# A change to a kernel

A Trainium2 kernel in Tile for eight cores. Each change is traced through the code before it is run; then its result is given, and at the end why.

## The inputs

From the reference program:

~~~python
kernel_name = 'mk_conv_seq_d2_conv_nchw128_84f03d'
~~~

The reference program's inputs, by name, type and shape, before any split over the cores:

~~~text
x: bfloat16 [4, 128, 64, 64]
L0_conv_norm_w: bfloat16 [128]
L0_conv_norm_b: bfloat16 [128]
L0_conv_qkv_w: bfloat16 [384, 128]
L0_conv_qkv_b: bfloat16 [384]
L0_conv_proj_w: bfloat16 [128, 128]
L0_conv_proj_b: bfloat16 [128]
L1_conv_w1: bfloat16 [128, 128, 3, 3]
L1_conv_alpha1: bfloat16 [1]
L1_conv_gamma1: bfloat16 [128]
L1_conv_beta1: bfloat16 [128]
L1_conv_w2: bfloat16 [128, 128, 3, 3]
L1_conv_alpha2: bfloat16 [1]
L1_conv_gamma2: bfloat16 [128]
L1_conv_beta2: bfloat16 [128]
~~~

## The kernel

This version passes the check below.

~~~python
import contextlib
import numpy as np
import concourse.bass as bass
from concourse import mybir
from concourse.kernels.custom_comms.operand import get_peer_info
from concourse.libnrt import PhysicalAddress, logical_to_physical_core_id
F32 = mybir.dt.float32
BF16 = mybir.dt.bfloat16
ACTF = mybir.ActivationFunctionType
ALU = mybir.AluOpType
NCHUNK = 4
CH = 512
NKB = 32
DV = 3072
EPS = 1e-5
SC = 32.0 ** -0.5
SAFE = 33.5
KIF = 22
GROUPS8 = [list(range(8))]
def input_shard_spec():
    return {"x": (("core_a", "core_b"), None, None, None)}
def _consts(nc):
    p = np.arange(128)
    ident = np.eye(128, dtype=np.float32)
    grp = (p[:, None] // 16 == p[None, :] // 16).astype(np.float32) / 16.0
    sel = np.zeros((128, 3), np.float32)
    for r in range(8):
        sel[2 * r, 0] = -0.125
        sel[2 * r + 1, 1] = 0.125
        sel[2 * r, 2] = 0.125
    head = (p[:, None] // 32 == np.arange(4)[None, :]).astype(np.float32)
    allc = np.concatenate([ident, grp, sel, head], axis=1)
    return nc.inline_tensor(allc, name="const_pack")
def kernel(tc, ins, outs):
    nc = tc.nc
    x = ins["x"]
    out = outs[0]
    V, S, T, G = nc.vector, nc.scalar, nc.tensor, nc.gpsimd
    const_d = _consts(nc)
    mk_d = nc.inline_tensor(np.tile(np.array([[0.0, 1.0], [1.0, 0.0]], np.float32)[:, None, :], (1, 128, 1)), name="mk_tab")
    pid = nc.sync.partition_id()
    half_sp = pid % 2
    with (
        tc.sbuf_pool(name="persist", bufs=1) as pp,
        tc.sbuf_pool(name="work", bufs=2) as wp,
        tc.sbuf_pool(name="pexp", bufs=5) as ep,
        tc.psum_pool(name="ps", bufs=1) as ps,
    ):
        PE, POOL = mybir.EngineType.PE, mybir.EngineType.Pool
        xt = pp.tile([128, 4096], BF16, name="xt")
        xo = pp.tile([128, 2048], BF16, name="xo")
        xf = x[0].rearrange("c h w -> c (h w)")
        cpk = pp.tile([128, 263], F32, name="cpk")
        wqkv = pp.tile([128, 3, 128], BF16, name="wqkv")
        wproj = pp.tile([128, 128], BF16, name="wproj")
        vr = pp.tile([16, 128], BF16, name="vr")
        alr = pp.tile([1, 2], BF16, name="alr")
        mk = pp.tile([128, 2], F32, name="mk")
        w1r = pp.tile([128, 1152], BF16, name="w1r")
        w2r = pp.tile([128, 1152], BF16, name="w2r")
        def row(r, ap, eng=nc.gpsimd):
            eng.dma_start(out=vr[r : r + 1, :], in_=ap.rearrange("(o c) -> o c", o=1))
        for i in range(4):
            nc.sync.dma_start(out=xt[:, i * 1024 : (i + 1) * 1024], in_=xf[:, i * 1024 : (i + 1) * 1024])
        nc.sync.dma_start(out=cpk[:], in_=const_d[:, :])
        nc.sync.dma_start(out=wqkv[:], in_=ins["L0_conv_qkv_w"].rearrange("(t o) c -> o t c", t=3))
        row(0, ins["L0_conv_norm_w"])
        row(1, ins["L0_conv_norm_b"])
        nc.gpsimd.dma_start(out=vr[2:5, :], in_=ins["L0_conv_qkv_b"].rearrange("(t c) -> t c", t=3))
        xs = x[0, :, bass.ds(half_sp * 32, 32), :].rearrange("c h w -> c (h w)")
        nc.sync.dma_start(out=xo[:], in_=xs)
        row(5, ins["L0_conv_proj_b"])
        row(6, ins["L1_conv_gamma1"])
        row(7, ins["L1_conv_beta1"])
        row(8, ins["L1_conv_gamma2"])
        row(9, ins["L1_conv_beta2"])
        nc.gpsimd.dma_start(out=alr[:, 0:1], in_=ins["L1_conv_alpha1"].rearrange("(a o) -> a o", o=1))
        nc.gpsimd.dma_start(out=alr[:, 1:2], in_=ins["L1_conv_alpha2"].rearrange("(a o) -> a o", o=1))
        nc.sync.dma_start(out=wproj[:], in_=ins["L0_conv_proj_w"][:, :])
        nc.sync.dma_start(out=w1r[:], in_=ins["L1_conv_w1"].rearrange("o i a b -> o (i a b)"))
        nc.sync.dma_start(out=w2r[:], in_=ins["L1_conv_w2"].rearrange("o i a b -> o (i a b)"))
        nc.sync.dma_start(out=mk[:], in_=mk_d[bass.ds(half_sp, 1), :, :].rearrange("a p f -> (a p) f"))
        pidv = nc.vector.partition_id()
        partner = (pidv // 2) * 2 + (1 - pidv % 2)
        identf = cpk[:, 0:128]
        grpf = cpk[:, 128:256]
        sel = cpk[0:16, 256:259]
        warm = pp.tile([1, 2], F32, name="warm")
        V.memset(warm[:], 0.0)
        S.preload_act_table_set("natural_log_exp_and_others")
        S.activation(out=warm[:, 1:2], in_=warm[:, 0:1], func=ACTF.Exp)
        ones = pp.tile([128, 32], BF16, name="ones")
        V.memset(ones[:], 1.0)
        onesr = pp.tile([1, 128], BF16, name="onesr")
        V.memset(onesr[:], 1.0)
        wdat = pp.tile([128, 512], BF16, name="wdat")
        V.memset(wdat[:], 0.0)
        grp_one = pp.tile([4, 1], F32, name="grp_one")
        V.memset(grp_one[:], 1.0)
        headb = pp.tile([128, 4], BF16, name="headb")
        ident = pp.tile([128, 128], BF16, name="ident")
        S.copy(out=ident[:], in_=identf)
        V.tensor_copy(out=headb[:], in_=cpk[:, 259:263])
        def psa(nm="sa"):
            return ps.tile([128, 2048], F32, name=nm, tag="sa")
        def psb(nm="sb"):
            return ps.tile([128, 1024], F32, name=nm, tag="sb")
        def misc(nm="misc"):
            return ps.tile([128, 512], F32, name=nm, tag="misc")
        st = pp.tile([128, 6, 6], F32, name="st")
        mea = pp.tile([128, 2], F32, name="mea")
        meb = pp.tile([128, 2], F32, name="meb")
        junk = pp.tile([128, 1024], BF16, name="junk")
        for i, s0 in enumerate((0, 512, 1024, 2560, 3072, 3584)):
            V.bn_stats(out=st[:, i, :], in_=xt[:, s0 : s0 + 512])
        S.activation(out=junk[:], in_=xt[:, 1536:2560], func=ACTF.Copy, scale=1.0 / 4096.0, accum_out=meb[:, 0:1])
        S.activation(out=junk[:], in_=xt[:, 1536:2560], func=ACTF.Square, scale=1.0 / 64.0, accum_out=meb[:, 1:2])
        V.bn_aggr(out=mea[:], in_=st[:].rearrange("p a b -> p (a b)"))
        V.scalar_tensor_tensor(out=mea[:, 1:2], in0=mea[:, 0:1], scalar=mea[:, 0:1], in1=mea[:, 1:2], op0=ALU.mult, op1=ALU.add)
        me = pp.tile([128, 2], F32, name="me")
        V.scalar_tensor_tensor(out=me[:], in0=mea[:], scalar=DV / 4096.0, in1=meb[:], op0=ALU.mult, op1=ALU.add)
        wU = pp.tile([128, 384], BF16, name="wU")
        wS = pp.tile([128, 384], BF16, name="wS")
        wpT = pp.tile([128, 128], BF16, name="wpT")
        vf = pp.tile([128, 10], F32, name="vf")
        alf = pp.tile([128, 2], F32, name="alf")
        kT = [pp.tile([128, 4096], BF16, name=f"kT{p}") for p in range(2)]
        qT = [pp.tile([128, 2048], BF16, name=f"qT{p}") for p in range(2)]
        va = pp.tile([128, NKB, 128], BF16, name="va")
        qbias = pp.tile([128, 1], F32, name="qbias")
        gs = pp.tile([128, 2], F32, name="gs")
        gBb = pp.tile([128, 1], BF16, name="gBb")
        xpad = pp.tile([128, 68, 66], BF16, name="xpad")
        h1 = pp.tile([128, 34, 66], BF16, name="h1")
        cw = [pp.tile([128, 9, 128], BF16, name=f"cw{j}") for j in range(2)]
        qbs = [pp.tile([128, 1152], BF16, name=f"wqb{j}") for j in range(2)]
        qfs = [pp.tile([128, 1152], F32, name=f"wq{j}") for j in range(2)]
        pb = pp.tile([128, 1], F32, name="pb")
        bnp = pp.tile([128, 2, 4], F32, name="bnp")
        bst = [pp.tile([128, 6, 6], F32, name=f"bst{j}") for j in range(2)]
        y1 = [pp.tile([128, 512], F32, name=f"y1_{j}") for j in range(3)]
        ye = pp.tile([128, 256], F32, name="ye")
        halo_s = pp.tile([128, 256], BF16, name="halo_s")
        halo_r = pp.tile([128, 8, 256], BF16, name="halo_r")
        pieces = ((0, 256), (256, 512), (512, 1024), (1024, 2048))
        gat = [pp.tile([128, 8, q1 - q0], BF16, name=f"gat{k}") for k, (q0, q1) in enumerate(pieces)]
        def rsqrt(dst, src):
            S.activation(out=dst, in_=src, func=ACTF.Ln)
            S.activation(out=dst, in_=dst, func=ACTF.Exp, scale=-0.5)
        region = contextlib.ExitStack()
        region.enter_context(tc.manual_schedule(engines={PE, POOL}))
        if True:
            def keep_warm(bank, n, w=512):
                for _ in range(n):
                    T.matmul(bank[:, 0:w], lhsT=wdat[:, 0:128], rhs=wdat[:, 0:w], start=True, stop=True)
            wb = psa("warmup")
            keep_warm(wb, 20)
            mt = ps.tile([128, 1024], BF16, name="mt", tag="misc")
            for t in range(3):
                T.transpose(mt[:, t * 128 : (t + 1) * 128], wqkv[:, t, :], ident[:])
            S.copy(out=wU[:], in_=mt[:, 0:384])
            mv5 = ps.tile([128, 1024], BF16, name="mv5", tag="sb")
            T.transpose(mv5[:, 0:5], vr[0:5, :], ident[0:5, 0:5])
            V.tensor_copy(out=vf[:, 0:5], in_=mv5[:, 0:5])
            gst = ps.tile([128, 512], F32, name="gst", tag="acc")
            T.matmul(gst[:, 0:2], lhsT=grpf, rhs=me[:], start=True, stop=True)
            keep_warm(wb, 7)
            V.tensor_copy(out=gs[:], in_=gst[:, 0:2])
            nvg = pp.tile([128, 6], F32, name="nvg")
            V.scalar_tensor_tensor(out=nvg[:, 0:1], in0=gs[:, 0:1], scalar=gs[:, 0:1], in1=gs[:, 1:2], op0=ALU.mult, op1=ALU.subtract)
            V.tensor_scalar(out=nvg[:, 1:2], in0=nvg[:, 0:1], scalar1=-1.0, scalar2=0.0, op0=ALU.mult, op1=ALU.max)
            V.tensor_scalar_add(out=nvg[:, 2:3], in0=nvg[:, 1:2], scalar1=EPS)
            rsqrt(nvg[:, 3:4], nvg[:, 2:3])
            V.tensor_scalar_mul(out=nvg[:, 4:5], in0=nvg[:, 3:4], scalar1=vf[:, 0:1])
            V.tensor_scalar_mul(out=wS[:, 128:256], in0=wU[:, 128:256], scalar1=nvg[:, 4:5])
            V.tensor_scalar_mul(out=wS[:, 0:128], in0=wU[:, 0:128], scalar1=nvg[:, 4:5])
            V.scalar_tensor_tensor(out=nvg[:, 0:1], in0=gs[:, 0:1], scalar=nvg[:, 4:5], in1=vf[:, 1:2], op0=ALU.mult, op1=ALU.subtract)
            V.tensor_scalar_mul(out=gBb[:], in0=nvg[:, 0:1], scalar1=-1.0)
            V.tensor_scalar_mul(out=wS[:, 256:384], in0=wU[:, 256:384], scalar1=nvg[:, 4:5])
            flat = [t_[:].rearrange("p a b -> p (a b)") for t_ in gat]
            sqk, pslow, ptr, sqq = flat[3][:, 0:4096], flat[3][:, 4096:8192], flat[2], flat[1]
            G.memset(xpad[:, 0:36, :], 0.0)
            G.memset(h1[:], 0.0)
            def even_odd(t_, i, o, n=2):
                return t_[:, i * 512 : (i + 1) * 512].rearrange("p (a o k) -> p a o k", a=2, o=2)[:, :, o, :]
            def square(dst, src, i):
                cols = slice(i * 512, (i + 1) * 512)
                G.tensor_mul(out=dst[:, cols], in0=src[:, cols], in1=src[:, cols])
            flag = pp.tile([1, 1], mybir.dt.int32, name="flag")
            def guard():
                m = misc()
                for b in range(48):
                    src = sqk[:, b * 128 : (b + 1) * 128] if b < 32 else sqq[:, (b - 32) * 128 : (b - 31) * 128]
                    T.matmul(m[:, 4 * b : 4 * b + 4], lhsT=src, rhs=headb[:], start=True, stop=True)
                    if b % 16 == 15:
                        yield
                mxn = pp.tile([128, 8], F32, name="mxn")
                V.tensor_reduce(out=mxn[:, 0:4], in_=m[:, 0:128].rearrange("p (b h) -> p h b", h=4), axis=mybir.AxisListType.X, op=ALU.max)
                V.tensor_reduce(out=mxn[:, 4:8], in_=m[:, 128:192].rearrange("p (b h) -> p h b", h=4), axis=mybir.AxisListType.X, op=ALU.max)
                yield "evac"
                m = misc()
                for j in range(2):
                    T.transpose(m[0:4, j * 128 : (j + 1) * 128], mxn[:, 4 * j : 4 * j + 4], identf)
                kq = pp.tile([4, 4], F32, name="kq")
                V.tensor_reduce(out=kq[:, 0:2], in_=m[0:4, 0:256].rearrange("p (j t) -> p j t", j=2), axis=mybir.AxisListType.X, op=ALU.max)
                V.tensor_mul(out=kq[:, 2:3], in0=kq[:, 0:1], in1=kq[:, 1:2])
                V.tensor_scalar(out=kq[:, 3:4], in0=kq[:, 2:3], scalar1=(SAFE / SC) ** 2, scalar2=0.0, op0=ALU.is_le, op1=ALU.add)
                yield "evac"
                m = misc()
                T.matmul(m[0:1, 0:1], lhsT=kq[:, 3:4], rhs=grp_one[:], start=True, stop=True)
                V.tensor_scalar(out=flag[:], in0=m[0:1, 0:1], scalar1=3.5, scalar2=0.0, op0=ALU.is_ge, op1=ALU.add)
                yield "evac"
            def make_k(i):
                m = misc()
                T.matmul(m[:], lhsT=wS[:, 128:256], rhs=xt[:, i * 512 : (i + 1) * 512], start=True, stop=True)
                V.tensor_copy(out=kT[0][:, i * 512 : (i + 1) * 512], in_=m[:])
                V.tensor_copy(out=even_odd(kT[1][64:128], i, 1), in_=even_odd(kT[0][0:64], i, 1))
                V.tensor_copy(out=even_odd(kT[1][0:64], i, 0), in_=even_odd(kT[0][64:128], i, 0))
                square(sqk, kT[0], i)
                yield
            def make_q(i, tile=None):
                m = misc() if tile is None else tile
                cols = slice(i * 512, (i + 1) * 512)
                T.matmul(m[:, 0:512], lhsT=wS[:, 0:128], rhs=xo[:, cols], start=True, stop=True)
                V.tensor_scalar_add(out=qT[0][:, cols], in0=m[:, 0:512], scalar1=qbias[:])
                V.tensor_copy(out=qT[1][64:128, cols], in_=qT[0][0:64, cols])
                V.tensor_copy(out=qT[1][0:64, cols], in_=qT[0][64:128, cols])
                square(sqq, qT[0], i)
                yield
            def make_v(i):
                m = misc()
                for j in range(4):
                    kb = 4 * i + j
                    T.matmul(m[:, j * 128 : (j + 1) * 128], lhsT=xt[:, kb * 128 : (kb + 1) * 128], rhs=wS[:, 256:384], start=True, stop=True)
                V.tensor_copy(out=va[:, 4 * i : 4 * i + 4, :], in_=m[:].rearrange("p (a b) -> p a b", a=4))
                yield
            def quant():
                m = misc()
                T.matmul(m[:, 0:2], lhsT=onesr[:], rhs=alr[:], start=True, stop=True)
                V.tensor_copy(out=alf[:], in_=m[:, 0:2])
                V.reciprocal(out=bnp[:, :, 0], in_=alf[:])
                neg = pp.tile([128, 2], F32, name="neg")
                V.tensor_scalar_mul(out=neg[:], in0=bnp[:, :, 0], scalar1=-1.0)
                V.tensor_max(out=neg[:], in0=neg[:], in1=bnp[:, :, 0])
                V.tensor_mul(out=bnp[:, :, 1], in0=neg[:], in1=alf[:])
                V.tensor_mul(out=neg[:], in0=neg[:], in1=neg[:])
                V.tensor_scalar_mul(out=bnp[:, :, 2], in0=neg[:], scalar1=64.0 * EPS)
                for j in range(2):
                    wr = (w1r, w2r)[j]
                    q = qfs[j]
                    E = G
                    E.tensor_scalar(out=q[:], in0=wr[:], scalar1=bnp[:, j, 0:1], scalar2=3.0, op0=ALU.mult, op1=ALU.min)
                    E.tensor_scalar(out=q[:], in0=q[:], scalar1=-4.0, scalar2=3072.0, op0=ALU.max, op1=ALU.add)
                    E.tensor_scalar(out=q[:], in0=q[:], scalar1=-3072.0, scalar2=12582912.0, op0=ALU.add, op1=ALU.add)
                    E.tensor_scalar(out=qbs[j][:], in0=q[:], scalar1=-12582912.0, scalar2=0.0, op0=ALU.add, op1=ALU.add)
                yield "evac"
            def params():
                m = ps.tile([128, 1024], BF16, name="mt", tag="misc")
                T.transpose(m[:, 0:128], wproj[:], ident[:])
                T.transpose(m[:, 128:138], vr[0:10, :], ident[0:10, 0:10])
                V.tensor_copy(out=wpT[:], in_=m[:, 0:128])
                V.tensor_copy(out=vf[:, 5:10], in_=m[:, 133:138])
                yield "evac"
                m = misc()
                T.matmul(m[:, 0:1], lhsT=wU[:, 256:384], rhs=gBb[:], start=True, stop=True)
                vb = pp.tile([128, 1], BF16, name="vb")
                V.tensor_add(out=vb[:], in0=m[:, 0:1], in1=vf[:, 4:5])
                yield "evac"
                m = misc()
                T.matmul(m[:, 0:1], lhsT=wpT[:], rhs=vb[:], start=True, stop=True)
                V.tensor_add(out=pb[:], in0=m[:, 0:1], in1=vf[:, 5:6])
                for j in range(2):
                    V.scalar_tensor_tensor(out=bnp[:, j, 3:4], in0=bnp[:, j, 1:2], scalar=8.0, in1=vf[:, 6 + 2 * j : 7 + 2 * j], op0=ALU.mult, op1=ALU.mult)
                yield
            def conv_tr(j, taps):
                m = ps.tile([128, 1024], BF16, name="mt", tag="misc")
                for n, t in enumerate(taps):
                    T.transpose(m[:, n * 128 : (n + 1) * 128], qbs[j][:].rearrange("p (i t) -> p i t", t=9)[:, :, t], ident[:])
                V.tensor_copy(out=cw[j][:, taps[0] : taps[-1] + 1, :], in_=m[:, 0 : len(taps) * 128].rearrange("p (a b) -> p a b", b=128))
                yield "evac" if len(taps) < 3 else None
            def conv_taps(dst, j, src, r0, nr):
                for t in range(9):
                    kh, kw = t // 3, t % 3
                    T.matmul(dst, lhsT=cw[j][:, t, :], rhs=src[:, r0 + kh : r0 + kh + nr, kw : kw + 64], start=(t == 0), stop=(t == 8))
                    yield
            def conv1_piece(c):
                r0, nr, k = {0: (1, 6, 0), 1: (7, 8, 1), 3: (25, 6, 2)}[c]
                m = misc()
                yield from conv_taps(m[:, 0 : nr * 64], 0, xpad, r0 + 1, nr)
                V.bn_stats(out=bst[0][:, k, :], in_=m[:, 0 : nr * 64])
                V.tensor_copy(out=y1[k][:, 0 : nr * 64], in_=m[:, 0 : nr * 64])
            def halo():
                G.tensor_copy(out=halo_s[:, 0:128].rearrange("p (a b) -> p a b", a=2), in_=xpad[:, 2:4, 1:65])
                G.tensor_copy(out=halo_s[:, 128:256].rearrange("p (a b) -> p a b", a=2), in_=xpad[:, 32:34, 1:65])
                with tc.collective(replica_groups=GROUPS8, shared_outs=[halo_r[:]], sems=1) as cc:
                    (recv,) = cc.sems
                    inc = cc.remote_dma_broadcast_einops(halo_r[:], halo_s[:], remote_sem=recv, repeat="R p f -> S p R f")
                    cc.wait_inc(recv, inc, acquire=[halo_r[:]])
                for r0, q0, k in ((0, 128, 0), (34, 0, 1)):
                    V.tensor_scalar_mul(
                        out=xpad[:, r0 : r0 + 2, 1:65],
                        in0=halo_r[:, bass.ds(partner, 1), q0 : q0 + 128].rearrange("p o (a b) -> p (o a) b", a=2),
                        scalar1=mk[:, k : k + 1],
                    )
                yield "evac"
            def edge_rows():
                m = misc()
                for t in range(9):
                    kh, kw = t // 3, t % 3
                    T.matmul(m[:, 0:256], lhsT=cw[0][:, t, :], rhs=xpad[:, kh : kh + 64, :].rearrange("p (e a) b -> p e a b", e=2)[:, :, 0:2, kw : kw + 64], start=(t == 0), stop=(t == 8))
                    yield
                V.bn_stats(out=bst[0][:, 3, :], in_=m[:, 64:192])
                V.tensor_copy(out=ye[:], in_=m[:, 0:256])
            def proj(c):
                m = misc()
                T.matmul(m[:], lhsT=wpT[:], rhs=atc[c][:], start=True, stop=True)
                resid(c, m[:], 0, 512)
                yield
            def resid(c, src, lo, n):
                r0 = 2 + 8 * c + lo // 64
                V.scalar_tensor_tensor(
                    out=xpad[:, r0 : r0 + n // 64, 1:65],
                    in0=src.rearrange("p (a b) -> p a b", b=64),
                    scalar=pb[:],
                    in1=xo[:, c * 512 + lo : c * 512 + lo + n].rearrange("p (a b) -> p a b", b=64),
                    op0=ALU.add,
                    op1=ALU.add,
                )
            sweeps = [(c, p) for c in (0, 3, 1, 2) for p in range(2)]
            units = [(s, kb) for s in range(8) for kb in range(NKB)]
            groups = []
            i = 0
            while i < len(units):
                n = 2 if len(groups) % 2 == 0 else 1
                groups.append(units[i : i + n])
                i += n
            NG = len(groups)
            s_t, p_t, acc, atc = {}, {}, {}, {}
            def emit_scores(g, n_fill=0, t=None):
                if t is None:
                    t = psa() if g % 2 == 0 else psb()
                keep_warm(t, n_fill, 384)
                s_t[g] = t
                for n, (s, kb) in enumerate(groups[g]):
                    c, p = sweeps[s]
                    for h in range(2):
                        r = 64 * (kb % 2) + 32 * h
                        T.matmul(
                            t[:, (2 * n + h) * CH : (2 * n + h + 1) * CH],
                            lhsT=kT[p ^ (kb % 2)][r : r + 32, kb * 128 : (kb + 1) * 128],
                            rhs=qT[p ^ (kb % 2)][r : r + 32, c * CH : (c + 1) * CH],
                            start=True,
                            stop=True,
                        )
            def emit_exp(g):
                n = len(groups[g])
                w = 2048 if g % 2 == 0 else 1024
                nm = "pa" if g % 2 == 0 else "pb"
                pt = ep.tile([128, w], BF16, name=nm, tag=nm)
                p_t[g] = pt
                S.activation(out=pt[:, 0 : n * 1024], in_=s_t.pop(g)[:, 0 : n * 1024], func=ACTF.Exp, scale=SC)
            def emit_pv(g, n):
                pt = p_t[g]
                s, kb = groups[g][n]
                c, p = sweeps[s]
                if s not in acc:
                    acc[s] = ps.tile([128, 512], F32, name="acc", tag="acc")
                a = acc[s]
                for h in range(2):
                    hh = 2 * p + h
                    rv = 64 * p + 32 * h
                    ro = 64 * (1 - p) + 32 * h
                    rhs = pt[:, (2 * n + h) * CH : (2 * n + h + 1) * CH]
                    T.matmul(a[rv : rv + 32, :], lhsT=va[:, kb, 32 * hh : 32 * hh + 32], rhs=rhs, start=(kb == 0), stop=(kb == NKB - 1), tile_position=(0, rv))
                    T.matmul(a[ro : ro + 32, :], lhsT=ones[:], rhs=rhs, start=(kb == 0), stop=(kb == NKB - 1), tile_position=(0, ro))
                if kb == NKB - 1 and s < 7:
                    finish_sweep(s)
            def finish_sweep(s):
                c, p = sweeps[s]
                a = acc.pop(s)
                cp = wp.tile([128, 512], F32, name="cp", tag="cp")
                V.tensor_copy(out=cp[:], in_=a[:])
                rec = wp.tile([128, 512], F32, name="rec", tag="rec")
                lo, hi = 64 * p, 64 * (1 - p)
                if p == 0:
                    atc[c] = wp.tile([128, 512], BF16, name="at", tag="at")
                V.reciprocal(out=rec[lo : lo + 64, :], in_=cp[hi : hi + 64, :])
                V.tensor_mul(out=atc[c][lo : lo + 64, :], in0=cp[lo : lo + 64, :], in1=rec[lo : lo + 64, :])
                if p == 1:
                    add_bg(now[0] + 3, proj(c))
                    add_bg(now[0] + 4, conv1_piece(c))
                    if c == 3:
                        add_bg(now[0] + 5, halo())
                        add_bg(now[0] + 15, edge_rows())
            later = []
            def add_bg(period, gen):
                later.append((period, gen))
                later.sort(key=lambda e: e[0])
            now = [0]
            m0, b0 = misc(), psb()
            qb2 = ps.tile([128, 512], F32, name="qb2", tag="acc")
            T.matmul(m0[:], lhsT=wS[:, 128:256], rhs=xt[:, 0:512], start=True, stop=True)
            T.matmul(b0[:, 0:512], lhsT=wS[:, 0:128], rhs=xo[:, 0:512], start=True, stop=True)
            T.matmul(b0[:, 512:513], lhsT=wU[:, 0:128], rhs=gBb[:], start=True, stop=True)
            T.matmul(qb2[:], lhsT=wS[:, 0:128], rhs=xo[:, 0:512], start=True, stop=True)
            V.tensor_add(out=qbias[:], in0=b0[:, 512:513], in1=vf[:, 2:3])
            S.copy(out=kT[0][:, 0:512], in_=m0[:])
            S.copy(out=even_odd(kT[1][64:128], 0, 1), in_=even_odd(m0[0:64], 0, 1))
            S.activation(out=qT[1][64:128, 0:512], in_=qb2[0:64, :], func=ACTF.Identity, bias=qbias[0:64])
            V.tensor_scalar_add(out=qT[0][:, 0:512], in0=b0[:, 0:512], scalar1=qbias[:])
            V.tensor_copy(out=qT[1][0:64, 0:512], in_=qT[0][64:128, 0:512])
            V.tensor_copy(out=even_odd(kT[1][0:64], 0, 0), in_=even_odd(kT[0][64:128], 0, 0))
            square(sqk, kT[0], 0)
            square(sqq, qT[0], 0)
            head_bg = []
            for i in range(1, 8):
                head_bg += [make_k(i), make_v(i - 1)]
            head_bg.append(make_v(7))
            add_bg(8, make_q(1))
            add_bg(9, make_q(2))
            add_bg(9, make_q(3))
            add_bg(10, quant())
            add_bg(11, guard())
            add_bg(12, params())
            for k, taps in enumerate(([0, 1, 2, 3], [4, 5, 6, 7], [8])):
                add_bg(22 + k, conv_tr(0, taps))
            for k, taps in enumerate(([0, 1, 2, 3], [4, 5, 6, 7], [8])):
                add_bg(45 + k, conv_tr(1, taps))
            cur = [None]
            def bg_step():
                if head_bg:
                    for _ in head_bg.pop(0):
                        pass
                    return 1
                if cur[0] is None and later and later[0][0] <= now[0]:
                    cur[0] = later.pop(0)[1]
                while cur[0] is not None:
                    r = next(cur[0], "end")
                    if r != "end":
                        return 0 if r == "evac" else 1
                    cur[0] = later.pop(0)[1] if later and later[0][0] <= now[0] else None
                return 0
            def fallback():
                AX = mybir.AxisListType.X
                fst = pp.tile([128, 8], F32, name="fst")
                ob = pp.tile([128, 128], BF16, name="ob")
                obT = pp.tile([128, 128], BF16, name="obT")
                qz = pp.tile([128, 128], BF16, name="qz")
                oacc = pp.tile([128, 128], F32, name="oacc")
                def half_scores(n):
                    t = psa("fs")
                    for j in range(4):
                        k0 = (4 * n + j) * 512
                        T.matmul(t[:, j * 512 : (j + 1) * 512], lhsT=qz[:], rhs=kT[0][:, k0 : k0 + 512], start=True, stop=True)
                    return t
                with tc.For_i(0, 16) as i:
                    qs = bass.ds(i * 128, 128)
                    V.memset(oacc[:], 0.0)
                    with tc.For_i(0, 4) as hh:
                        mask = cpk[:, bass.ds(hh + 259, 1)]
                        V.tensor_scalar_mul(out=qz[:], in0=qT[0][:, qs], scalar1=mask)
                        t = half_scores(0)
                        V.tensor_reduce(out=fst[:, 0:1], in_=t[:], axis=AX, op=ALU.max)
                        t = half_scores(1)
                        V.tensor_reduce(out=fst[:, 1:2], in_=t[:], axis=AX, op=ALU.max)
                        V.tensor_max(out=fst[:, 2:3], in0=fst[:, 0:1], in1=fst[:, 1:2])
                        V.tensor_scalar_mul(out=fst[:, 3:4], in0=fst[:, 2:3], scalar1=-SC)
                        S.activation(out=pslow[:, 2048:4096], in_=t[:], func=ACTF.Exp, scale=SC, bias=fst[:, 3:4], accum_out=fst[:, 4:5])
                        t = half_scores(0)
                        S.activation(out=pslow[:, 0:2048], in_=t[:], func=ACTF.Exp, scale=SC, bias=fst[:, 3:4], accum_out=fst[:, 5:6])
                        V.tensor_add(out=fst[:, 6:7], in0=fst[:, 4:5], in1=fst[:, 5:6])
                        V.reciprocal(out=fst[:, 7:8], in_=fst[:, 6:7])
                        for n in range(2):
                            u = ps.tile([128, 2048], BF16, name="ft", tag="sb")
                            for j in range(16):
                                kb = 16 * n + j
                                T.transpose(u[:, j * 128 : (j + 1) * 128], pslow[:, kb * 128 : (kb + 1) * 128], ident[:])
                            V.tensor_copy(out=ptr[:, n * 2048 : (n + 1) * 2048], in_=u[:])
                        m = misc("fo")
                        for kb in range(NKB):
                            T.matmul(m[:, 0:128], lhsT=ptr[:, kb * 128 : (kb + 1) * 128], rhs=va[:, kb, :], start=(kb == 0), stop=(kb == NKB - 1))
                        V.tensor_scalar_mul(out=ob[:], in0=m[:, 0:128], scalar1=fst[:, 7:8])
                        u = ps.tile([128, 2048], BF16, name="fu", tag="sb")
                        T.transpose(u[:, 0:128], ob[:], ident[:])
                        V.scalar_tensor_tensor(out=oacc[:], in0=u[:, 0:128], scalar=mask, in1=oacc[:], op0=ALU.mult, op1=ALU.add)
                    V.tensor_copy(out=obT[:], in_=oacc[:])
                    m = misc("fp")
                    T.matmul(m[:, 0:128], lhsT=wpT[:], rhs=obT[:], start=True, stop=True)
                    V.scalar_tensor_tensor(out=xo[:, qs], in0=m[:, 0:128], scalar=pb[:], in1=xo[:, qs], op0=ALU.add, op1=ALU.add)
                for t_ in [wpT, pb, qT[0], qT[1]] + list(atc.values()) + [p_t[g] for g in sorted({g for g, _ in pvq})]:
                    V.memset(t_[:], 0.0)
                for t_ in acc.values():
                    V.memset(t_[:], 1.0)
            pvq = []
            LAG = 2
            for k in range((NG + 1) // 2):
                now[0] = k
                if k == KIF - 1:
                    safe = nc.values_load(flag[0:1, 0:1], min_val=0, max_val=1)
                if k == KIF:
                    keep_warm(misc("fill"), 4)
                    region.close()
                    with tc.If(safe < 1):
                        fallback()
                    region.enter_context(tc.manual_schedule(engines={PE, POOL}))
                emit_scores(2 * k)
                emit_exp(2 * k)
                busy_pe = bool(head_bg)
                tb = None
                if busy_pe:
                    bg_step()
                    if k < 2:
                        tb = psb()
                        keep_warm(tb, 2 - k)
                n_pv = min(4, len(pvq) - LAG)
                n_bg, done_pv = None, 0
                for j in range(n_pv):
                    if j and groups[pvq[0][0]][pvq[0][1]][1] == 0:
                        break
                    emit_pv(*pvq.pop(0))
                    done_pv += 1
                    if j == 1:
                        if busy_pe:
                            emit_scores(2 * k + 1, 0, tb)
                            emit_exp(2 * k + 1)
                        n_bg = bg_step()
                if n_bg is None:
                    if busy_pe:
                        emit_scores(2 * k + 1, 0, tb)
                        emit_exp(2 * k + 1)
                    n_bg = bg_step()
                n_fill = 0 if busy_pe else max(0, 5 - done_pv - n_bg)
                pvq += [(2 * k, n) for n in range(len(groups[2 * k]))]
                if 2 * k + 1 < NG:
                    if not busy_pe:
                        emit_scores(2 * k + 1, n_fill)
                        emit_exp(2 * k + 1)
                    pvq += [(2 * k + 1, n) for n in range(len(groups[2 * k + 1]))]
            for e in pvq:
                emit_pv(*e)
            for gen in [cur[0]] + [e[1] for e in later]:
                for _ in gen or ():
                    pass
            c, p = sweeps[7]
            a = acc.pop(7)
            lo, hi = 64 * p, 64 * (1 - p)
            m = psb("plast")
            dmy = psa("dmy")
            keep_warm(dmy, 4)
            t1 = misc("t1")
            conv_t1 = conv_taps(t1[:, 0:256], 0, xpad, 16, 4)
            for n, (q0, w) in enumerate(((0, 256), (256, 256))):
                r_ = wp.tile([128, 512], F32, name="rec", tag="rec")[lo : lo + 64, q0 : q0 + w]
                S.activation(out=r_, in_=a[hi : hi + 64, q0 : q0 + w], func=ACTF.Ln)
                S.activation(out=r_, in_=r_, func=ACTF.Exp, scale=-1.0)
                V.tensor_mul(out=atc[c][lo : lo + 64, q0 : q0 + w], in0=a[lo : lo + 64, q0 : q0 + w], in1=r_)
                if n:
                    for _ in range(4):
                        next(conv_t1)
                T.matmul(m[:, 512 * n : 512 * n + w], lhsT=wpT[:], rhs=atc[c][:, q0 : q0 + w], start=True, stop=True)
                if n == 0:
                    keep_warm(dmy, 2)
                resid(c, m[:, 512 * n : 512 * n + w], q0, w)
            for _ in conv_t1:
                pass
            t2 = ps.tile([128, 512], F32, name="t2", tag="acc")
            for _ in conv_taps(t2[:, 0:384], 0, xpad, 20, 6):
                pass
            V.bn_stats(out=bst[0][:, 4, :], in_=t1[:, 0:256])
            V.bn_stats(out=bst[0][:, 5, :], in_=t2[:, 0:384])
            keep_warm(dmy, 3)
            def bn_exchange(j, npieces, bank):
                gamma, beta, eps = bnp[:, j, 3:4], vf[:, 7 + 2 * j : 8 + 2 * j], bnp[:, j, 2:3]
                bmv = pp.tile([128, 2], F32, name=f"bmv{j}")
                V.bn_aggr(out=bmv[:], in_=bst[j][:, 0:npieces, :].rearrange("p a b -> p (a b)"))
                V.scalar_tensor_tensor(out=bmv[:, 1:2], in0=bmv[:, 0:1], scalar=bmv[:, 0:1], in1=bmv[:, 1:2], op0=ALU.mult, op1=ALU.add)
                srecv = pp.tile([128, 8, 2], F32, name=f"srecv{j}")
                with tc.collective(replica_groups=GROUPS8, shared_outs=[srecv[:]], sems=1) as cc:
                    (recv,) = cc.sems
                    inc = cc.remote_dma_broadcast_einops(srecv[:], bmv[:], remote_sem=recv, repeat="R p f -> S p R f")
                    cc.wait_inc(recv, inc, acquire=[srecv[:]])
                if j == 0:
                    keep_warm(dmy, 14)
                g2 = pp.tile([128, 4], F32, name=f"g2_{j}")
                V.tensor_reduce(out=g2[:, 0:2], in_=srecv[:].rearrange("p r f -> p f r"), axis=mybir.AxisListType.X, op=ALU.add)
                V.tensor_mul(out=g2[:, 2:3], in0=g2[:, 0:1], in1=g2[:, 0:1])
                nv = pp.tile([128, 6], F32, name=f"nv{j}")
                V.scalar_tensor_tensor(out=nv[:, 0:1], in0=g2[:, 1:2], scalar=8.0, in1=g2[:, 2:3], op0=ALU.mult, op1=ALU.subtract)
                V.tensor_scalar(out=nv[:, 1:2], in0=nv[:, 0:1], scalar1=0.0, scalar2=eps, op0=ALU.max, op1=ALU.add)
                rsqrt(nv[:, 3:4], nv[:, 1:2])
                V.tensor_scalar(out=nv[:, 2:3], in0=g2[:, 0:1], scalar1=gamma, scalar2=-0.125, op0=ALU.mult, op1=ALU.mult)
                V.tensor_scalar_mul(out=nv[:, 4:5], in0=nv[:, 3:4], scalar1=gamma)
                E = V if j == 0 else G
                E.tensor_scalar(out=nv[:, 5:6], in0=nv[:, 2:3], scalar1=nv[:, 3:4], scalar2=beta, op0=ALU.mult, op1=ALU.add)
                return nv
            nv = bn_exchange(0, 6, psb("bnx0"))
            A1, B1 = nv[:, 4:5], nv[:, 5:6]
            abm = pp.tile([128, 4], F32, name="abm")
            def rows3(ap):
                return ap.rearrange("p (a b) -> p a b", b=64)
            def h_act(r, src, k=None):
                sc, bi = (A1, B1) if k is None else (abm[:, 2 * k : 2 * k + 1], abm[:, 2 * k + 1 : 2 * k + 2])
                n = src.shape[-1] // 64
                S.activation(out=h1[:, r : r + n, 1:65], in_=rows3(src), func=ACTF.Relu, scale=sc, bias=bi)
            def h_dve(r, src):
                w = src.shape[-1]
                z = wp.tile([128, 512], BF16, name="hz", tag="hz")[:, 0:w]
                V.tensor_scalar(out=z, in0=src, scalar1=A1, scalar2=B1, op0=ALU.mult, op1=ALU.add)
                V.tensor_scalar_max(out=h1[:, r : r + w // 64, 1:65], in0=rows3(z), scalar1=0.0)
            h_act(8, y1[1][:, 0:256])
            h_act(12, y1[1][:, 256:384])
            h_dve(14, y1[1][:, 384:512])
            h_dve(20, t2[:, 0:384])
            h_act(16, t1[:, 0:256])
            h_act(26, y1[2][:, 0:384])
            V.tensor_scalar_mul(out=abm[:, 0:2], in0=nv[:, 4:6], scalar1=mk[:, 0:1])
            V.tensor_scalar_mul(out=abm[:, 2:4], in0=nv[:, 4:6], scalar1=mk[:, 1:2])
            S.activation(out=h1[:, 1:33:31, 1:65], in_=rows3(ye[:, 64:192]), func=ACTF.Relu, scale=A1, bias=B1)
            h_act(33, ye[:, 192:256], 1)
            h_act(0, ye[:, 0:64], 0)
            h_dve(2, y1[0][:, 0:384])
            c2b = psb("c2b")
            b2 = {1: c2b[:, 0:512]}
            n_st = 0
            for r0, nr in ((8, 4), (12, 4)):
                for _ in conv_taps(b2[1][:, (r0 - 8) * 64 : (r0 - 8 + nr) * 64], 1, h1, r0, nr):
                    pass
            V.bn_stats(out=bst[1][:, 0, :], in_=b2[1])
            for i, t_ in ((2, misc("c2c")), (3, ps.tile([128, 512], F32, name="c2d", tag="acc"))):
                b2[i] = t_[:]
                for _ in conv_taps(b2[i], 1, h1, 8 * i, 8):
                    pass
                V.bn_stats(out=bst[1][:, i - 1, :], in_=b2[i])
            c2s = psa("c2s")
            b2[0] = (c2s[:, 0:256], c2b[:, 512:768])
            for n in range(2):
                for _ in conv_taps(b2[0][n], 1, h1, 4 * n, 4):
                    pass
                V.bn_stats(out=bst[1][:, 3 + n, :], in_=b2[0][n])
            nv = bn_exchange(1, 5, c2s[:, 512:1024])
            A2, B2 = nv[:, 4:5], nv[:, 5:6]
            fin = [pp.tile([128, q1 - q0], BF16, name=f"fin{k}") for k, (q0, q1) in enumerate(pieces)]
            spare = [wp.tile([128, 512], F32, name="ftmp", tag="ftmp") for _ in range(2)] + y1
            for src, q0, w, k in ((b2[0][0], 0, 256, 0), (b2[0][1], 256, 256, 1), (b2[1], 512, 512, 2), (b2[2], 1024, 512, 3), (b2[3], 1536, 512, 3)):
                tmp = spare.pop(0)
                r0 = 2 + q0 // 64
                V.scalar_tensor_tensor(out=rows3(tmp[:, 0:w]), in0=rows3(src), scalar=A2, in1=xpad[:, r0 : r0 + w // 64, 1:65], op0=ALU.mult, op1=ALU.add)
                f0 = q0 - pieces[k][0]
                S.activation(out=fin[k][:, f0 : f0 + w], in_=tmp[:, 0:w], func=ACTF.Relu, bias=B2)
            region.close()
            region.enter_context(tc.manual_schedule(engines={PE, POOL, mybir.EngineType.SP}))
            of = out.rearrange("b c (h r) w -> c b h (r w)", h=2)
            for k, (q0, q1) in enumerate(pieces):
                nc.sync.dma_start(out=of[:, 0, 0, q0:q1], in_=fin[k][:])
            with tc.collective(replica_groups=GROUPS8, shared_outs=[g_[:] for g_ in gat], sems=4) as cc:
                sems = cc.sems
                for arm in tc.SwitchCoreId([POOL, mybir.EngineType.SP], n=128):
                    rank = arm.logical % 8
                    base = arm.logical - rank
                    def peer(r):
                        return PhysicalAddress.from_phys(logical_to_physical_core_id(base + r, arm.node_id_4), node_id=arm.node_id_4)
                    if rank == 0:
                        cc.wait_entry_barrier(synchronizes=[g_[:] for g_ in gat])
                        for k, (q0, q1) in enumerate(pieces):
                            total = sum(bin(get_peer_info(peer(r), arm.pa).peer_dma_mask).count("1") for r in range(1, 8))
                            cc.wait_inc(sems[k], total, acquire=[gat[k][:]])
                            if q1 - q0 < 512:
                                nc.sync.dma_start(out=of[:, 0:4, 1, q0:q1], in_=gat[k][:, 1:8:2, :])
                                nc.sync.dma_start(out=of[:, 1:4, 0, q0:q1], in_=gat[k][:, 2:8:2, :])
                                continue
                            for r in range(1, 8):
                                nc.sync.dma_start(out=of[:, r // 2, r % 2, q0:q1], in_=gat[k][:, r, :])
                    else:
                        info = get_peer_info(arm.pa, peer(0))
                        for k in range(4):
                            cc.remote_dma(gat[k][:, rank, :], fin[k][:], remote_sem=sems[k], pid=info.peer_pid, routing_id=info.peer_routing_id, dma_engine_mask=info.peer_dma_mask)
        region.close()
~~~

## The check

Each version is built for the chip and then run in the instruction-level simulator with its race detector on. The run must end, and the outputs must be finite and agree with the reference within bounds. A version can fail by a data race, a semaphore race, a deadlock, NaN or inf, wrong values, a read of memory that it has not written, or a refusal by the build. The simulator fills memory that was never written with NaN and refuses most reads of bytes that still belong to an earlier tile. Tile gives a tile its slot at its first write; tiles of one tag take their slots in the order in which the code first writes them, while other ready work may be reordered; a deadlock over slots is found when the kernel is built.

## Change 1, to the kernel above

~~~diff
--- before.py
+++ after.py
@@ -142,7 +142,7 @@
         ye = pp.tile([128, 256], F32, name="ye")
         halo_s = pp.tile([128, 256], BF16, name="halo_s")
         halo_r = pp.tile([128, 8, 256], BF16, name="halo_r")
-        pieces = ((0, 256), (256, 512), (512, 1024), (1024, 2048))
+        pieces = ((0, 256), (256, 512), (512, 1024), (1024, 1536), (1536, 2048))
         gat = [pp.tile([128, 8, q1 - q0], BF16, name=f"gat{k}") for k, (q0, q1) in enumerate(pieces)]
         def rsqrt(dst, src):
             S.activation(out=dst, in_=src, func=ACTF.Ln)
@@ -178,7 +178,7 @@
             V.tensor_scalar_mul(out=gBb[:], in0=nvg[:, 0:1], scalar1=-1.0)
             V.tensor_scalar_mul(out=wS[:, 256:384], in0=wU[:, 256:384], scalar1=nvg[:, 4:5])
             flat = [t_[:].rearrange("p a b -> p (a b)") for t_ in gat]
-            sqk, pslow, ptr, sqq = flat[3][:, 0:4096], flat[3][:, 4096:8192], flat[2], flat[1]
+            sqk, pslow, ptr, sqq = flat[4], flat[3], flat[2], flat[1]
             G.memset(xpad[:, 0:36, :], 0.0)
             G.memset(h1[:], 0.0)
             def even_odd(t_, i, o, n=2):
@@ -641,7 +641,7 @@
             A2, B2 = nv[:, 4:5], nv[:, 5:6]
             fin = [pp.tile([128, q1 - q0], BF16, name=f"fin{k}") for k, (q0, q1) in enumerate(pieces)]
             spare = [wp.tile([128, 512], F32, name="ftmp", tag="ftmp") for _ in range(2)] + y1
-            for src, q0, w, k in ((b2[0][0], 0, 256, 0), (b2[0][1], 256, 256, 1), (b2[1], 512, 512, 2), (b2[2], 1024, 512, 3), (b2[3], 1536, 512, 3)):
+            for src, q0, w, k in ((b2[0][0], 0, 256, 0), (b2[0][1], 256, 256, 1), (b2[1], 512, 512, 2), (b2[2], 1024, 512, 3), (b2[3], 1536, 512, 4)):
                 tmp = spare.pop(0)
                 r0 = 2 + q0 // 64
                 V.scalar_tensor_tensor(out=rows3(tmp[:, 0:w]), in0=rows3(src), scalar=A2, in1=xpad[:, r0 : r0 + w // 64, 1:65], op0=ALU.mult, op1=ALU.add)
@@ -652,7 +652,7 @@
             of = out.rearrange("b c (h r) w -> c b h (r w)", h=2)
             for k, (q0, q1) in enumerate(pieces):
                 nc.sync.dma_start(out=of[:, 0, 0, q0:q1], in_=fin[k][:])
-            with tc.collective(replica_groups=GROUPS8, shared_outs=[g_[:] for g_ in gat], sems=4) as cc:
+            with tc.collective(replica_groups=GROUPS8, shared_outs=[g_[:] for g_ in gat], sems=5) as cc:
                 sems = cc.sems
                 for arm in tc.SwitchCoreId([POOL, mybir.EngineType.SP], n=128):
                     rank = arm.logical % 8
@@ -664,12 +664,8 @@
                         for k, (q0, q1) in enumerate(pieces):
                             total = sum(bin(get_peer_info(peer(r), arm.pa).peer_dma_mask).count("1") for r in range(1, 8))
                             cc.wait_inc(sems[k], total, acquire=[gat[k][:]])
-                            if q1 - q0 < 512:
-                                nc.sync.dma_start(out=of[:, 0:4, 1, q0:q1], in_=gat[k][:, 1:8:2, :])
-                                nc.sync.dma_start(out=of[:, 1:4, 0, q0:q1], in_=gat[k][:, 2:8:2, :])
-                                continue
-                            for r in range(1, 8):
-                                nc.sync.dma_start(out=of[:, r // 2, r % 2, q0:q1], in_=gat[k][:, r, :])
+                            nc.sync.dma_start(out=of[:, 0:4, 1, q0:q1], in_=gat[k][:, 1:8:2, :])
+                            nc.sync.dma_start(out=of[:, 1:4, 0, q0:q1], in_=gat[k][:, 2:8:2, :])
                     else:
                         info = get_peer_info(arm.pa, peer(0))
                         for k in range(4):
~~~

### Trace

1. The diff, hunk by hunk.
- `pieces` goes from four ranges to five: the last, (1024, 2048), becomes (1024, 1536) and (1536, 2048). `gat` follows with five tiles.
- The aliases move: `sqk` becomes `flat[4]` and `pslow` becomes `flat[3]`. `ptr` and `sqq` stay on `flat[2]` and `flat[1]`.
- The final loop sends the `b2[3]` block to k = 4 instead of k = 3. `fin` follows `pieces`.
- The last collective takes `sems=5` instead of 4.
- On rank 0, the two strided output DMAs now serve every piece, and the `continue` and the seven-DMA loop go.
- The sender's `for k in range(4):` appears only as context.

2. Shapes of `gat`. The widths are 256, 256, 512, 512, 512, so bf16 bytes per partition are 4096, 4096, 8192, 8192, 8192, in all 32768. Before, they were 4096 + 4096 + 8192 + 16384 = 32768. `fin` totals 2048 columns either way. There is no growth beyond padding, so space is settled.

3. Do the aliases still hold enough columns? `flat[4]` has 8 * 512 = 4096 columns. `square(sqk, kT[0], i)` writes i*512 to (i+1)*512 for i = 0 to 7, with last column 4095. `guard` reads `sqk[:, b*128 : (b+1)*128]` for b = 0 to 31, again ending at 4096. The writes for i = 0 come before the scores, those for i = 1 to 7 from `make_k`, and `guard` is queued at period 11, after `head_bg` has emptied. Every read column has its writer.

4. `pslow` is `flat[3]`, 4096 columns. The fallback writes `pslow[:, 2048:4096]` and `pslow[:, 0:2048]`, and reads kb*128 for kb up to 31. It fits exactly. `ptr` (4096 columns) and `sqq` (2048 columns, squares i = 0 to 3) are untouched. The split of `sqk` and `pslow` into separate tiles removes an alias within one tile and adds none.

5. Can a peer write `gat` while a core still uses the aliases? All five tiles are in `shared_outs=[g_[:] for g_ in gat]`, and rank 0 calls `cc.wait_entry_barrier(synchronizes=[g_[:] for g_ in gat])` over the same list. `gat[4]` is covered there as `gat[3]` was.

6. The final loop by hand.
- (0, 256, k 0): f0 = 0, `fin[0]` filled 0:256.
- (1024, 512, k 3): f0 = 1024 - 1024 = 0, `fin[3]` filled 0:512, its whole width.
- (1536, 512, k 4): f0 = 1536 - 1536 = 0, `fin[4]` filled 0:512.
`spare` holds two `ftmp` tiles and three `y1`, five in all, for five pops. Each `fin` tile is fully written before its output DMA reads it.

7. The local stores `of[:, 0, 0, q0:q1]` from `fin[k]` cover 0 to 2048 in five runs, with matching shapes.

8. The widened strided DMAs. For k = 3, the destination `of[:, 0:4, 1, 1024:1536]` has shape [128, 4, 512], and `gat[3][:, 1:8:2, :]` picks ranks 1, 3, 5, 7: [128, 4, 512]. The second is `of[:, 1:4, 0, ...]`, [128, 3, 512], from ranks 2, 4, 6. Rank r maps to batch r // 2 and half r % 2, which equals the removed loop. Partitions stay on dim 0 and the later steps remain inside the row (the largest element is 7*512 + 511 = 4095), so the Trainium skill's rule about partition steps on the SBUF side of a DMA is kept. The removed block held no wait; `cc.wait_inc` stands above it.

9. Semaphores. `sems=5` gives sems[0] to sems[4], so the index is legal on rank 0. Who increments each? Rank 0 runs `for k, (q0, q1) in enumerate(pieces)`, k = 0 to 4. Each trip asks `cc.wait_inc(sems[k], total, acquire=[gat[k][:]])`, with `total` the summed popcount of seven peers' DMA masks, a positive number.

10. The senders, ranks 1 to 7, run `for k in range(4):` with `cc.remote_dma(gat[k][:, rank, :], fin[k][:], remote_sem=sems[k], ...)`.
- k = 0: columns 0:256 go to `gat[0]`, sems[0] reaches the total once all seven land.
- k = 2: columns 512:1024, sems[2].
- k = 3: now `fin[3]`, columns 1024:1536, sems[3].
- The loop ends there. No trip has k = 4.
So `fin[4]` is not sent, and sems[4] receives nothing from any peer.

11. Could another line raise sems[4]? The only `remote_sem=sems[...]` is in that sender loop. The two other exchanges, `halo` and `bn_exchange`, use the `recv` of their own collectives. The entry barrier is a separate call and names no sems entry. On rank 0's fifth trip the wait therefore stands at 0 increments against a positive total. The passing code had four pieces and four trips, so its counts agreed; here they are five and four.

12. Is something met before that wait? Stale data in `gat[4]` would be read only by DMAs written after the wait, so it is not reached. On the senders `fin[4]` is still stored locally to `of`, which is harmless. Shapes, aliases and bounds closed in steps 3 to 8.

13. Weighing. The one fault is the missing fifth send. It depends on no schedule: rank 0 waits for increments on sems[4] that no instruction issues, which the Trainium skill's page on debugging hangs names as an unsatisfiable semaphore wait. The forecast is a hang, found either by the build or by the simulator stopping on rank 0.

Verdict before the run: it deadlocks (chance of passing: 2 in 100).

### Result

The version deadlocked.

~~~text
concourse.bass_interp.DeadlockException: Deadlock detected!
 Core 0 deadlocked waiting for Sem97 (barrier_Pool_Activation_PE_DVE_SP_release), sem=0 is_ge 1 in instruction I-8771
 Core 0 deadlocked waiting for Sem97 (barrier_Pool_Activation_PE_DVE_SP_release), sem=0 is_ge 1 in instruction I-8773
~~~

## Trying a fix

Steps 10 and 11 found this fault: the senders' `for k in range(4):` never sends `fin[4]`, so rank 0's count on `sems[4]` stays unmet. The message prints only its likely consequence: core 0 held at Sem97, a barrier release at 0 where 1 is needed, in I-8771 and I-8773.

~~~diff
--- before.py
+++ after.py
@@ -669,5 +669,5 @@
                     else:
                         info = get_peer_info(arm.pa, peer(0))
-                        for k in range(4):
+                        for k in range(5):
                             cc.remote_dma(gat[k][:, rank, :], fin[k][:], remote_sem=sems[k], pid=info.peer_pid, routing_id=info.peer_routing_id, dma_engine_mask=info.peer_dma_mask)
         region.close()
~~~

With five trips each of ranks 1 to 7 sends `fin[4]` into its slice of `gat[4]` and raises `sems[4]`, by the same mask that rank 0 counts, so all five totals are met. `fin[4]` is 512 columns wide, as is each slice. The new risks are one more remote send per core and the strided stores of the wider pieces, which have not run to the end yet; their shapes agree, so both weigh little. Chance of passing: 90 in 100.

The patched version passed the check.

The run confirms that five sends meet the five totals; the patched version was not run on a chip. The patch cures the fault and gives up no part of the change. The forecast's "one more remote send per core" is false for rank 0, which sends nothing; it holds for ranks 1 to 7. `range(5)` and `sems=5` stay literals that must follow `pieces`. No run tested the other hunks alone.

## Why change 1 failed

The deciding rule is that an announced count needs senders to supply it; it comes from the code and from what `cc.wait_inc` does. The call executes nothing by itself: later accesses of `gat[4]` wait for the count, here the two `nc.sync.dma_start` reads, and so does the end of the kernel. Before the change, four pieces, `sems=4` and `range(4)` agreed. A chip would hang too (not run): the Trainium skill's page on debugging hangs lists unsatisfiable semaphore waits as a cause.

The trace in hindsight. The forecast was right, and steps 10 and 11 decided it.

Step 11 has the wait standing at 0 "On rank 0's fifth trip", as if the call of step 9 were itself the wait. The call executes no wait by itself; the reads of `gat[4]` and the kernel's end wait for the count. The missing increments and the outcome are unchanged.

The patched version settles the open places of steps 3 to 8 for the paths that the simulator ran: the moved aliases, the five `fin` tiles and the strided stores. `pslow` is used only in `fallback()`, under `tc.If(safe < 1)`, and nothing shown tells whether that branch was taken. No second fault was named.

To carry over. When a tuple of pieces grows, check every loop and constant that must match its length, the sender's trip count as well as the semaphore count and the receiver's announced totals.
